# A change to a kernel

A Trainium2 kernel in raw Bass. Each change is traced through the code before it is run; then its result is given, and at the end why.

## The inputs

From the reference program:

~~~python
kernel_name = 'mk_macaron_d1_jaxref_r4_f59096'
_drawn_inputs = setup_inputs
def setup_inputs(seed: int=0):
    np.random.seed(seed)
    _w = jnp.asarray
    def _L0_attn_setup():
        import jax, jax.numpy as jnp
        import numpy as np
        B, S, D = (2, 512, 512)
        HQ = 16
        DH = D // HQ
        key = jax.random.key(seed)
        ks = jax.random.split(key, 9)
        sd = 1.0 / np.sqrt(D)
        return {'x': jax.random.normal(ks[0], (B, S, D), jnp.float32), 'Wq': jax.random.normal(ks[1], (D, D), jnp.float32) * sd, 'bq': jnp.zeros((D,), jnp.float32), 'Wk': jax.random.normal(ks[2], (D, DH), jnp.float32) * sd, 'bk': jnp.zeros((DH,), jnp.float32), 'Wv': jax.random.normal(ks[3], (D, DH), jnp.float32) * sd, 'bv': jnp.zeros((DH,), jnp.float32), 'Wo': jax.random.normal(ks[4], (D, D), jnp.float32) * sd, 'bo': jnp.zeros((D,), jnp.float32)}
    _L0_attn_in = _L0_attn_setup()
    def _L0_ffn_setup():
        import jax, jax.numpy as jnp
        import numpy as np
        TOPK = 6
        CAP = 256
        ROUTE_SCALE = 1.0
        key = jax.random.key(seed)
        k = jax.random.split(key, 6)
        B, T, C = (2, 512, 512)
        E, H, HS = (64, 64, 128)
        std = 0.01
        return {'x': jax.random.normal(k[0], (B, T, C), jnp.float32), 'w_gate': jax.random.normal(k[1], (C, E), jnp.float32) * std, 'w_shared_up': jax.random.normal(k[2], (C, 2 * HS), jnp.float32) * std, 'w_shared_down': jax.random.normal(k[3], (HS, C), jnp.float32) * std, 'w_up': jax.random.normal(k[4], (E, C, 2 * H), jnp.float32) * std, 'w_down': jax.random.normal(k[5], (E, H, C), jnp.float32) * std}
    _L0_ffn_in = _L0_ffn_setup()
    _d = {'L0_attn_x': _L0_attn_in['x'], 'L0_attn_Wq': _L0_attn_in['Wq'], 'L0_attn_bq': _L0_attn_in['bq'], 'L0_attn_Wk': _L0_attn_in['Wk'], 'L0_attn_bk': _L0_attn_in['bk'], 'L0_attn_Wv': _L0_attn_in['Wv'], 'L0_attn_bv': _L0_attn_in['bv'], 'L0_attn_Wo': _L0_attn_in['Wo'], 'L0_attn_bo': _L0_attn_in['bo'], 'L0_ffn_w_gate': _L0_ffn_in['w_gate'], 'L0_ffn_w_shared_up': _L0_ffn_in['w_shared_up'], 'L0_ffn_w_shared_down': _L0_ffn_in['w_shared_down'], 'L0_ffn_w_up': _L0_ffn_in['w_up'], 'L0_ffn_w_down': _L0_ffn_in['w_down']}
    _x0 = _d['L0_attn_x']
    _d['L0_attn_x'] = jax.random.normal(jax.random.fold_in(jax.random.key(seed), 1), (2, 2048, 512), dtype=_x0.dtype)
    del _x0
    return _d
def setup_inputs(seed=0):
    import zlib
    import numpy as np
    out = dict(_drawn_inputs(seed))
    spreads = {'L0_attn_bq': (0.0, 0.8),
     'L0_attn_bk': (0.0, 0.8),
     'L0_attn_bv': (0.0, 0.1),
     'L0_attn_bo': (0.0, 0.1)}
    factors = {'L0_ffn_w_gate': 8.0,
     'L0_ffn_w_shared_up': 8.0,
     'L0_ffn_w_shared_down': 8.0,
     'L0_ffn_w_up': 8.0,
     'L0_ffn_w_down': 8.0}
    for name, (base, spread) in spreads.items():
        noise = np.random.default_rng([zlib.crc32(name.encode()), seed]).standard_normal(out[name].shape)
        drawn = base * np.exp(spread * noise) if base else spread * noise
        out[name] = jnp.asarray(drawn.astype(out[name].dtype))
    for name, factor in factors.items():
        out[name] = (out[name] * factor).astype(out[name].dtype)
    return out
~~~

## The kernel

This version passes the check below. Parts that the changes do not touch are left out, as marked.

~~~python
from contextlib import ExitStack
import concourse.bass as bass
from concourse import mybir
F32 = mybir.dt.float32
F32R = mybir.dt.float32r
BF16 = mybir.dt.bfloat16
U32 = mybir.dt.uint32
ALU = mybir.AluOpType
ACT = mybir.ActivationFunctionType
X = mybir.AxisListType.X
P = 128
B, S, C = 2, 2048, 512
N = B * S
NT = N // P
# ... lines 15 to 22 left out
DH, HQ = 32, 16
HG = 4
QT = 512
STEPS = S // P
CHUNKS = N // QT
GPC = HQ // HG
GROUPS = CHUNKS * GPC
A = 32
def begin(eng, *sems):
    for s in sems:
        eng.sem_inc(s, A)
class Memory:
    def __init__(self, nc, ctx, tag):
        self.nc, self.ctx, self.tag, self.made = nc, ctx, tag, []
    def sb(self, name, shape, dt=F32):
        return self.ctx.enter_context(self.nc.sbuf_tensor(f"{self.tag}_{name}", shape, dt))
    def ps(self, name, shape, dt=F32):
        return self.ctx.enter_context(self.nc.psum_tensor(f"{self.tag}_{name}", shape, dt))
    def sem(self, name):
        self.made.append(self.nc.alloc_semaphore(f"{self.tag}_{name}"))
        return self.made[-1]
# ... lines 44 to 46 left out
    def sems(self, name, n):
        return [self.sem(f"{name}{i}") for i in range(n)]
def setup(nc, ctx):
    m = Memory(nc, ctx, "c")
    k = {
# ... lines 52 to 57 left out
        "place": m.sb("place", [P, CAP]),
        "below": m.sb("below", [P, NT]),
        "lane": m.sb("lane", [P, 1]),
        "table": m.sb("table", [P, E, HALVES], U32),
        "pool_on": m.sem("pool_on"),
        "dve_on": m.sem("dve_on"),
    }
    s_set = m.sem("set")
    with nc.Block() as block:
        @block.gpsimd
        def _(pool):
            begin(pool, s_set)
# ... lines 70 to 78 left out
            pool.iota(k["below"][:, :], pattern=[[P, NT]], base=-N, channel_multiplier=1,
# ... lines 80 to 83 left out
            pool.sem_inc(k["pool_on"], 1)
# ... lines 85 to 89 left out
            pool.sem_inc(k["pool_on"], 1)
    return k
def route(nc, tag, k, wts, x_d, xn_d, sums, copy_x):
# ... lines 93 to 95 left out
    row_view = xn_d[0:N, :].rearrange("(i t p) c -> i p t c", t=TURN, p=P)
    with ExitStack() as ctx:
# ... lines 98 to 135 left out
        s_x = m.sems("x", 2)
# ... lines 137 to 149 left out
        s_so = m.sems("so", 2)
# ... lines 151 to 161 left out
        with nc.Block() as block:
            @block.sync
            def _(sp):
                begin(sp, s_w, *s_x, *s_so, s_row, s_nil)
# ... lines 166 to 174 left out
                sp.dma_start(xn_d[N:N + P, :], zero[:, :]).then_inc(s_nil, 16)
                for part in sums:
                    sp.dma_start(part[N:N + P, :], zero[:, 0:C]).then_inc(s_nil, 16)
                for s in range(NT + TURN):
# ... lines 179 to 181 left out
                    if s < NT:
                        sp.wait_ge(s_sh, A + s + 1)
                        sp.dma_start(sums[1][s * P:(s + 1) * P, :], sh[:, s % 2, :]).then_inc(s_so[s % 2], 16)
# ... lines 185 to 188 left out
                    if j == 3 and copy_x and i < NTURN:
                        half = slice(i * TURN * P, (i + 1) * TURN * P)
                        sp.dma_start(sums[0][half, :].rearrange("(p n) c -> p (n c)", p=P),
# ... lines 192 to 197 left out
            def _(pool):
                begin(pool, s_rs, s_hot, s_zero)
                pool.memset(zero[:, :], 0.0).then_inc(s_zero, 1)
                def rsqrt(t):
                    pool.wait_ge(s_ve, A + t + 1)
                    pool.sem_inc(k["pool_on"], 1)
                    pool.wait_ge(s_xn, A + t - 1)
                    pool.sem_inc(k["pool_on"], 1)
                    pool.tensor_tensor(rstd[:, t % 2:t % 2 + 1], ve[:, t % 2:t % 2 + 1], k["half"][:, :], ALU.pow
                                       ).then_inc(s_rs, 1)
                def one_hots(t):
                    i, j = t // TURN, t % TURN
                    pool.wait_ge(s_pd, A + i + 1)
                    pool.sem_inc(k["pool_on"], 1)
                    pool.wait_ge(s_oh, A + t - 1)
                    pool.sem_inc(k["pool_on"], 1)
                    for q in range(TOPK):
                        ins = pool.tensor_scalar(hot[:, t % 2, q, :], k["place"][:, :], pos[i % 2][:, j, q:q + 1],
                                                 k["below"][:, t:t + 1], ALU.is_equal, ALU.mult)
# ... lines 217 to 223 left out
            def _(pe):
                begin(pe, s_tr, s_up, s_dn, s_pos, s_oh)
# ... lines 226 to 285 left out
            def _(act):
                begin(act, s_xT, s_sg, s_sh)
# ... lines 288 to 311 left out
            def _(dve):
                begin(dve, s_mo, s_ag, s_ve, s_sel, s_gs, s_xn, s_hs, s_mask, s_wd, s_pd, s_tab)
                def moments(t):
                    i, j = t // TURN, t % TURN
                    dve.wait_ge(s_x[i % 2], A + (i // 2 + 1) * 16)
                    dve.sem_inc(k["dve_on"], 1)
                    dve.bn_stats(stats[:, t % 2, :], xt[i % 2][:, j, :]).then_inc(s_mo, 1)
                def aggregate(t):
                    dve.wait_ge(s_mo, A + t + 1)
                    dve.sem_inc(k["dve_on"], 1)
                    dve.bn_aggr(mv[:, t % 4, :], stats[:, t % 2, :]).then_inc(s_ag, 1)
                def variance(t):
                    dve.wait_ge(s_ag, A + t + 1)
                    dve.wait_ge(s_rs, A + t - 1)
                    dve.tensor_scalar(ve[:, t % 2:t % 2 + 1], mv[:, t % 4, 1:2], EPS, None, ALU.add).then_inc(s_ve, 1)
                def normalise(t):
# ... lines 328 to 332 left out
                    dve.tensor_scalar(xn[:, t % RING, 0:C], xt[i % 2][:, j, :], mv[:, t % 4, 0:1],
                                      rstd[:, t % 2:t % 2 + 1], ALU.subtract, ALU.mult).then_inc(s_xn, 1)
                def gated(t):
                    h = t % 2
                    dve.wait_ge(s_sg, A + t + 1)
                    dve.tensor_tensor(gs[:, h, :], sg[:, h, :], pU[:, h, HS:2 * HS], ALU.mult).then_inc(s_gs, 1)
                def hidden(t):
# ... lines 340 to 342 left out
                    dve.tensor_tensor(hs[:, h, :], gs[:, h, :], pU[:, h, 0:HS], ALU.mult).then_inc(s_hs, 1)
                def select(i):
# ... lines 345 to 347 left out
                    for j in range(TURN):
                        dve.wait_ge(s_sel, base + (j + 1))
                        dve.sem_inc(k["dve_on"], 1)
                        dve.max_index(i8[:, j, :], v8[:, j, :], sc[i % 3][:, j, :]).then_inc(s_sel, 1)
                    dve.tensor_reduce(wsum[:, :], v8[:, :, 0:TOPK], X, ALU.add).then_inc(s_sel, 1)
# ... lines 353 to 361 left out
                def picks(i):
                    base = A + 1 + i * 16
                    dve.reciprocal(wrec[:, :], wsum[:, :]).then_inc(s_sel, 1)
# ... lines 365 to 369 left out
                    dve.tensor_tensor(own[:, :, :], sc[i % 3][:, :, :], mask[:, :, :], ALU.mult).then_inc(s_sel, 1)
                    with nc.allow_low_precision(reason="counts up to 32 are exact in bfloat16"):
                        dve.tensor_reduce(msum[:, :], mask[:, :, :].rearrange("p j e -> p e j"), X,
                                          ALU.add).then_inc(s_sel, 1)
# ... lines 374 to 377 left out
                def place(i):
                    base = A + 1 + i * 16
                    dve.wait_ge(s_pos, A + i + 1)
                    dve.tensor_tensor(
                        eqp[:, :, :, :], eq[i % 2][:, :, :, :],
                        pP[:, 0:TURN * E].rearrange("p (j e) -> p j e", e=E).unsqueeze(2)
                        .to_broadcast([P, TURN, TOPK, E]), ALU.mult).then_inc(s_sel, 1)
                    dve.wait_ge(s_sel, base + 14)
                    dve.tensor_tensor(cum[:, :], cum[:, :], msum[:, :], ALU.add).then_inc(s_sel, 1)
                    dve.wait_ge(s_sel, base + 15)
                    dve.wait_ge(s_hot, A + (i - 1) * TURN)
                    dve.tensor_reduce(pos[i % 2][:, :, :], eqp[:, :, :, :], X, ALU.add).then_inc(s_pd, 1)
# ... lines 390 to 416 left out
                dve.tensor_scalar(free[:, :, :], found, 0.0, k["lane"][:, :], ALU.is_equal, ALU.mult).then_inc(s_tab, 1)
# ... lines 418 to 422 left out
def experts(nc, tag, k, w_up, w_down, xn_d, sums):
# ... lines 424 to 428 left out
    with ExitStack() as ctx:
# ... lines 430 to 441 left out
        s_g = m.sems("g", RING)
        s_w = m.sems("w", 2)
        s_wd = m.sems("wd", 2)
        s_add = m.sems("add", 2)
# ... lines 446 to 452 left out
        s_dn = m.sems("dn", 2)
# ... lines 454 to 457 left out
        with nc.Block() as block:
# ... lines 459 to 471 left out
            def _(pool):
                def gather(e):
                    if e >= RING:
                        pool.wait_ge(s_ea, A + (e - RING + 1) * HALVES)
                        pool.sem_inc(k["pool_on"], 1)
                        pool.wait_ge(s_ed, A + (e - RING + 1) * HALVES)
                        pool.sem_inc(k["pool_on"], 1)
# ... lines 479 to 484 left out
                def add_rows(e):
                    for a in range(2):
# ... lines 487 to 490 left out
                        pool.sem_inc(k["pool_on"], 1)
                        if e > 0:
                            pool.wait_ge(s_add[a], e * (16 * HALVES))
                            pool.sem_inc(k["pool_on"], 1)
# ... lines 495 to 504 left out
                for a in range(2):
                    pool.wait_ge(s_add[a], PAIRS * (16 * HALVES))
                    pool.sem_inc(k["pool_on"], 1)
# ... lines 508 to 584 left out
            def _(dve):
# ... lines 586 to 591 left out
                def hidden(e):
                    dve.wait_ge(s_sg, A + e + 1)
                    dve.tensor_tensor(gs[:, :], sg[:, :], pU[e % 2][:, 0, :], ALU.mult).then_inc(s_gs, 1)
                    dve.wait_ge(s_gs, A + e + 1)
                    dve.wait_ge(s_dn[1], A + (e - 1) * HALVES)
                    dve.tensor_tensor(hid[e % 2][:, :], gs[:, :], pU[e % 2][:, 1, :], ALU.mult).then_inc(s_hid, 1)
# ... lines 598 to 616 left out
def combine(nc, tag, sums, out):
    with ExitStack() as ctx:
# ... lines 619 to 621 left out
        s_g = m.sems("g", RING)
        s_add = m.sem("add")
        s_out = m.sems("out", RING)
# ... lines 625 to 655 left out
def project(nc, tag, k, w, q_d, kT, v_sb, sums, xb_d):
    wq, bq, wk, bk, wv, bv, wo, bo = w
    NORM = 3
    RING = 4
    scale = float(DH) ** -0.5
    with ExitStack() as ctx:
        m = Memory(nc, ctx, tag)
        wq_sb = m.sb("wq", [P, CK, C])
        wk_sb = m.sb("wk", [P, CK, 3, DH])
        wv_sb = m.sb("wv", [P, CK, DH])
        bo_sb = m.sb("bo", [P, C])
        bq_sb = m.sb("bq", [P, GPC])
        bqs = m.sb("bqs", [P, GPC])
        bk_sb = m.sb("bk", [P, 1])
        bv_sb = m.sb("bv", [P, DH])
# ... lines 671 to 676 left out
        xT = [m.sb(f"xT{b}", [P, CK, QT]) for b in range(2)]
        q32 = [m.sb(f"q32{b}", [P, QT]) for b in range(2)]
        qhi = [m.sb(f"qhi{b}", [P, QT], F32R) for b in range(2)]
        qlo = [m.sb(f"qlo{b}", [P, QT], F32R) for b in range(2)]
        k32 = m.sb("k32", [P, QT])
        pT = m.ps("pT", [P, 2, CK, P])
        pQ = m.ps("pQ", [P, 2, QT])
        pK = m.ps("pK", [P, QT])
# ... lines 685 to 687 left out
        s_bq = m.sem("bq")
        s_g = m.sems("g", RING)
        s_xo = m.sems("xo", RING)
        s_add = m.sem("add")
# ... lines 692 to 707 left out
        s_q = m.sems("q", 2)
        q_view = q_d.rearrange("(c g l p) n -> c g l p n", c=CHUNKS, g=GPC, l=2)
# ... lines 710 to 714 left out
        with nc.Block() as block:
            @block.sync
            def _(sp):
                begin(sp, s_w, *s_q, *s_g, *s_xo)
                sp.dma_start(wq_sb[:, :, :], wq.rearrange("(k p) n -> p k n", p=P)).then_inc(s_w, 16)
                for r in range(3):
                    sp.dma_start(wk_sb[:, :, r, :], wk.rearrange("(k p) n -> p k n", p=P)).then_inc(s_w, 16)
                    sp.dma_start(bk_sb[r * DH:(r + 1) * DH, :], bk.rearrange("(n a) -> n a", a=1)).then_inc(s_w, 16)
                sp.dma_start(wv_sb[:, :, :], wv.rearrange("(k p) n -> p k n", p=P)).then_inc(s_w, 16)
                for g in range(GPC):
                    sp.dma_start(bq_sb[:, g:g + 1], bq[g * P:(g + 1) * P].rearrange("(n a) -> n a", a=1)).then_inc(s_w, 16)
                sp.dma_start(bo_sb[:, :], bo.rearrange("(a n) -> a n", a=1).to_broadcast([P, C])).then_inc(s_w, 16)
                sp.dma_start(bv_sb[:, :], bv.rearrange("(a n) -> a n", a=1).to_broadcast([P, DH])).then_inc(s_w, 16)
                def load(i):
                    sp.wait_ge(s_xo[i % RING], A + i // RING * 16)
                    for a in range(2):
                        src = sums[a][i * (TURN * P):(i + 1) * (TURN * P), :].rearrange("(t p) c -> p t c", p=P)
                        sp.dma_start(got[i % RING][a][:, :, :], src).then_inc(s_g[i % RING], 16)
                def store_x(i):
                    sp.wait_ge(s_xb, A + (i + 1) * TURN)
                    dst = xb_d[i * (TURN * P):(i + 1) * (TURN * P), :].rearrange("(t p) c -> p t c", p=P)
                    sp.dma_start(dst, got[i % RING][0][:, :, :]).then_inc(s_xo[i % RING], 16)
                def store_q(c):
                    for g in range(GPC):
                        sp.wait_ge(s_hi, A + c * GPC + (g + 1))
                        sp.dma_start(q_view[c, g, 0, :, :], qhi[g % 2][:, :].bitcast(F32)).then_inc(s_q[g % 2], 16)
                        sp.wait_ge(s_lo, A + c * GPC + (g + 1))
                        sp.dma_start(q_view[c, g, 1, :, :], qlo[g % 2][:, :].bitcast(F32)).then_inc(s_q[g % 2], 16)
                for i in range(3):
                    load(i)
                for i in range(NTURN):
# ... lines 746 to 749 left out
                    store_x(i)
# ... lines 751 to 753 left out
                for b in range(2):
                    sp.wait_ge(s_q[b], A + 32 * GROUPS // 2)
            @block.gpsimd
            def _(pool):
                begin(pool, s_rs)
                def rsqrt(t, n):
                    pool.wait_ge(s_ve, A + t + 1)
                    pool.sem_inc(k["pool_on"], 1)
# ... lines 762 to 768 left out
            def _(pe):
                begin(pe, s_tr, s_pq, s_pv, s_pk)
# ... lines 771 to 784 left out
                def values(t, j, b):
                    pe.wait_ge(s_vb, A + t - 1)
                    for c in range(CK):
                        ins = pe.matmul(pV[:, j % 2, 0:DH], xT[b][:, c, j * P:(j + 1) * P], wv_sb[:, c, :],
                                        start=c == 0, stop=c == CK - 1)
                    ins.then_inc(s_pv, 1)
                def keys(i, b):
                    pe.wait_ge(s_kh, A + i * 2)
                    for c in range(CK):
                        ins = pe.matmul(pK[0:3 * DH, :], wk_sb[:, c, :, :].rearrange("p r d -> p (r d)"),
# ... lines 795 to 807 left out
            def _(act):
                begin(act, s_xT, s_q32, s_hi, s_kh, s_bq)
                def queries(i, g):
# ... lines 811 to 815 left out
                    act.wait_ge(s_q[g % 2], A + (i * 2 + g // 2) * 32)
                    act.activation(qhi[g % 2][:, :], q32[g % 2][:, :], ACT.Copy).then_inc(s_hi, 1)
                def keys(i):
                    act.wait_ge(s_pk, A + i + 1)
                    act.activation(kT[0:3 * DH, bass.ds(i * QT, QT)], pK[0:3 * DH, :], ACT.Identity,
                                   bias=bk_sb[0:3 * DH, :]).then_inc(s_kh, 1)
                    act.wait_ge(s_kl, A + i)
                    act.activation(k32[2 * DH:3 * DH, :], pK[2 * DH:3 * DH, :], ACT.Identity,
                                   bias=bk_sb[2 * DH:3 * DH, :]).then_inc(s_kh, 1)
# ... lines 825 to 840 left out
            def _(dve):
                begin(dve, s_add, s_st, s_ve, s_xn, s_xb, s_vb, s_lo, s_kl, s_one)
                def x_tile(t):
                    return got[t // TURN % RING][0][:, t % TURN, :]
                def add_sums(t, i, j):
                    dve.wait_ge(s_g[i % RING], A + (i // RING + 1) * 32)
                    dve.tensor_tensor(x_tile(t), x_tile(t), got[i % RING][1][:, j, :], ALU.add).then_inc(s_add, 1)
                def moments(t, j):
                    dve.wait_ge(s_add, A + t + 1)
                    dve.sem_inc(k["dve_on"], 1)
                    dve.bn_stats(stats[:, j, :], x_tile(t)).then_inc(s_st, 1)
                def aggregate(t, j):
                    dve.wait_ge(s_st, A + t * 2 + 1)
                    dve.sem_inc(k["dve_on"], 1)
                    dve.bn_aggr(mv[:, j, :], stats[:, j, :]).then_inc(s_st, 1)
                def variance(t, j):
                    dve.wait_ge(s_st, A + t * 2 + 2)
                    dve.tensor_scalar(ve[:, j:j + 1], mv[:, j, 1:2], EPS, None, ALU.add).then_inc(s_ve, 1)
                def normalise(t, j):
                    dve.wait_ge(s_rs, A + t + 1)
                    dve.wait_ge(s_tr, A + t - TURN + 1)
                    dve.tensor_scalar(xn[:, j, :], x_tile(t), mv[:, j, 0:1], rstd[:, j:j + 1],
                                      ALU.subtract, ALU.mult).then_inc(s_xn, 1)
                def output_bias(t):
                    dve.wait_ge(s_xn, A + t + 1)
                    dve.tensor_tensor(x_tile(t), x_tile(t), bo_sb[:, :], ALU.add).then_inc(s_xb, 1)
                def query_low(i, g):
                    dve.wait_ge(s_hi, A + i * GPC + (g + 1))
                    dve.wait_ge(s_q[g % 2], A + (i * 2 + g // 2) * 32)
                    dve.tensor_tensor(qlo[g % 2][:, :], q32[g % 2][:, :], qhi[g % 2][:, :].bitcast(F32),
                                      ALU.subtract).then_inc(s_lo, 1)
                def values(t, j):
                    dve.wait_ge(s_pv, A + t + 1)
                    dve.tensor_tensor(v_sb[:, bass.ds(t, 1), :].rearrange("p a d -> p (a d)"),
                                      pV[:, j % 2, 0:DH], bv_sb[:, :], ALU.add).then_inc(s_vb, 1)
                def key_low(i):
                    dve.wait_ge(s_kh, A + i * 2 + 2)
                    part = kT[2 * DH:3 * DH, bass.ds(i * QT, QT)]
                    dve.tensor_tensor(part, k32[2 * DH:3 * DH, :], part.bitcast(F32), ALU.subtract).then_inc(s_kl, 1)
                def slot(t, i, j, b):
                    n = (j - NORM) % TURN
                    new, old, done = comes(t), comes(t - 1), comes(t - NORM)
                    if new:
                        add_sums(t, i, j)
                    if old:
# ... lines 886 to 888 left out
                    if old:
# ... lines 890 to 894 left out
                    if old:
# ... lines 896 to 900 left out
                dve.memset(kT[3 * DH:4 * DH, :].bitcast(F32), 0.0).then_inc(s_one, 1)
                dve.wait_ge(s_one, A + 1)
                dve.memset(kT[3 * DH:3 * DH + 2, :].bitcast(F32), 1.0).then_inc(s_one, 1)
                dve.wait_ge(s_w, A + 14 * 16)
                slots(slot, 2)
# ... lines 906 to 912 stand in the diff
        kT = m.sb("kT", [P, N], F32R)
        v_sb = m.sb("v", [P, NT, DH])
        project(nc, tag + "p", k, w, q_d, kT, v_sb, sums, xb_d)
        PROBS = 4
        HALF = HG * QT // 2
        BLOCKS = S // 512
# ... lines 919 to 936 stand in the diff
        pD = m.ps("pD", [P, QT])
        pM = m.ps("pM", [P, 3, 512])
        s_wo = m.sem("wo")
        s_q = m.sems("q", GPC)
        s_xl = m.sem("xl")
        s_xs = m.sem("xs")
        s_init = m.sem("init")
        s_sc = m.sem("sc")
# ... lines 945 to 953 stand in the diff
        s_mr = m.sem("mr")
        s_mx = m.sem("mx")
# ... lines 956 to 959 left out
        def o_raw(g):
            return o_new if g == 0 else o_n[g]
        def items_before(c, g):
            out = 0 if isinstance(c, int) and c == 0 else 4 * (c - 1) + (4 if g > 1 else 0)
            return ITEMS + ITEMS * (GPC * c + g) + out
        def chunks(body):
            def run(eng):
                body(0, 0)
                with eng.Fori(1, CHUNKS // 2 - 1) as c:
                    body(c, 0)
                body(CHUNKS // 2 - 1, 0)
                with eng.Fori(CHUNKS // 2, CHUNKS - 1) as c:
                    body(c, 1)
                body(CHUNKS - 1, 1)
            return run
# ... lines 975 to 981 stand in the diff
                        src = view[bass.ds(c, 1), g, low, :, :, :].rearrange("c d h n -> (c d) h n")
                        sp.dma_start(qT[g][row * DH:(row + 1) * DH, :, :].bitcast(F32), src).then_inc(s_q[g], 16)
                for g in range(GPC):
                    load(0, g)
                sp.dma_start(wo_sb[:, :, :], wo.rearrange("(g p) n -> p g n", p=P)).then_inc(s_wo, 16)
                xb_view = xb_d.rearrange("(c t p) n -> c p t n", t=HG, p=P)
                xo_view = x_out.rearrange("(c t p) n -> c p t n", t=HG, p=P)
                def load_x(c):
                    sp.dma_start(xo[:, :, :], xb_view[bass.ds(c, 1), :, :, :].rearrange("c p t n -> (c p) t n")
                                 ).then_inc(s_xl, 16)
                def store_x(c):
                    sp.wait_ge(s_mr, A + items_before(c + 1, 2))
# ... lines 994 to 999 stand in the diff
                        load(c, g)
                        if g == 1:
# ... lines 1002 to 1012 stand in the diff
                for g in range(GPC):
                    sp.wait_ge(s_q[g], A + 48 * CHUNKS)
                sp.wait_ge(s_wo, A + 16)
# ... lines 1016 to 1045 stand in the diff
                            normalise(c - 1, GPC - 1)
                chunks(body)(pool)
                normalise(CHUNKS - 1, GPC - 1)
            @block.scalar
            def _(act):
                begin(act, s_ex, s_dc, s_sha)
                def exponential(G, t, h):
                    act.wait_ge(s_sc, A + G * (STEPS * HG) + (4 * t + h + 1))
                    if h == 0:
                        act.wait_ge(s_pv, A + G * STEPS + (t - PROBS + 1))
                        act.wait_ge(s_pair, A + G * STEPS + 2 * ((t - PROBS) // 2 + 1))
                    at = (HG * t + h) % 3
                    act.activation(prob[t % PROBS][:, h * QT:(h + 1) * QT], pS[:, at, :], ACT.Exp).then_inc(s_ex, 1)
                def copy_shift(G, g, h):
                    if h == 2:
                        act.wait_ge(s_x, A + G + 1)
# ... lines 1062 to 1069 stand in the diff
                        G = GPC * c + g
                        first = g == 0 and isinstance(c, int) and c == 0
# ... lines 1072 to 1078 stand in the diff
                                copy_shift(G + 1, (g + 1) % GPC, h)
                            for h in range(HG):
                                exponential(G + 1, 0, h)
                for h in (2, 3):
                    copy_shift(0, 0, h)
                for h in range(HG):
                    exponential(0, 0, h)
                chunks(body)(act)
                copy_d(GROUPS - 1)
            @block.tensor
            def _(pe):
                begin(pe, s_sc, s_pv, s_sum, s_mp, s_x)
                def scores(G, g, t, h, batch):
                    at = (HG * t + h) % 3
                    if t or h == 3:
                        pe.wait_ge(s_ex, A + G * (STEPS * HG) + (HG * t + h - 2))
                    if t == 0 and h == 0:
                        pe.wait_ge(s_ex, A + G * (STEPS * HG))
                    if t == 0 and h < 2:
                        pe.wait_ge(s_shd, A + G * 2 + h + 1)
                    elif t == 0:
# ... lines 1100 to 1103 left out
                def maxima(base, r, n, g, batch, G):
                    unit, part = n // BLOCKS, n % BLOCKS
                    t, h = unit // HG, unit % HG
# ... lines 1107 to 1110 left out
                    key = batch * S + part * 512
                    pe.matmul(pM[:, r % 3, :], qT[g][0:3 * DH, h, t * P:(t + 1) * P], kT[0:3 * DH, key:key + 512],
                              start=True, stop=True).then_inc(s_mp, 1)
                def output(base, r, c, t):
                    pe.wait_ge(s_mr, A + base + max(r - 2, 0))
                    if t == 0:
                        pe.wait_ge(s_on, A + GPC * (c + 1))
                    for g in range(GPC):
                        ins = pe.matmul(pM[:, r % 3, :], o_n[g][:, t * P:(t + 1) * P], wo_sb[:, g, :],
                                        start=g == 0, stop=g == GPC - 1)
                    ins.then_inc(s_mp, 1)
                def transposed_shifts(G):
                    pe.wait_ge(s_shift, A + G + 1)
                    for t in range(HG):
                        ins = pe.transpose(pM[:, 2, t * P:(t + 1) * P],
                                           shift[:, t, :, :].rearrange("p h d -> p (h d)"), k["ident"][:, :])
                    ins.then_inc(s_x, 1)
                def values(G, t, batch):
                    pe.wait_ge(s_ex, A + G * (STEPS * HG) + HG * (t + 1))
                    if t == 0:
                        pe.wait_ge(s_oc, A + G)
                    for h in range(HG):
# ... lines 1133 to 1145 stand in the diff
                    static = isinstance(c, int)
                    last = static and c == CHUNKS - 1 and g == GPC - 1
                    first = static and c == 0 and g == 0
                    to_project = g == 1 and not (static and c == 0)
                    nxt = (g + 1) % GPC
                    ahead = 1 if static and c == CHUNKS // 2 - 1 and nxt == 0 else batch
                    base = items_before(c, g)
                    n = r = 0
                    if not last:
                        pe.wait_ge(s_q[nxt], A + 48 * (c + (2 if nxt == 0 else 1)))
                    for h in range(1, HG):
                        scores(G, g, 0, h, batch)
                        if not last:
                            maxima(base, r, n, nxt, ahead, G)
# ... lines 1160 to 1167 stand in the diff
                                maxima(base, r, n, nxt, ahead, G)
                                n, r = n + 1, r + 1
                        for _ in range(HG, more):
                            maxima(base, r, n, nxt, ahead, G)
                            n, r = n + 1, r + 1
                        if to_project and s in OUT_STEPS:
# ... lines 1174 to 1183 stand in the diff
                    for g in range(GPC):
                        group(c, g, batch)
                pe.wait_ge(s_q[0], A + 48)
                for n in range(ITEMS):
                    maxima(0, n, n, 0, 0, None)
                pe.wait_ge(s_init, 1)
                transposed_shifts(0)
# ... lines 1191 to 1197 stand in the diff
            @block.vector
            def _(dve):
                begin(dve, s_mr, s_mx, s_shift, s_shd, s_rec, s_oc)
                def maxima(base, r, n):
                    unit, part = n // BLOCKS, n % BLOCKS
                    dve.wait_ge(s_mp, A + base + r + 1)
                    dve.tensor_reduce(mx[:, unit, part:part + 1], pM[:, r % 3, :], X, ALU.max).then_inc(s_mr, 1)
                def output(base, r, c, t):
                    dve.wait_ge(s_mp, A + base + r + 1)
                    dve.wait_ge(s_xl, A + 16 * (c + 1))
                    dve.tensor_tensor(xo[:, t, :], xo[:, t, :], pM[:, r % 3, :], ALU.add).then_inc(s_mr, 1)
# ... lines 1209 to 1218 left out
                def copy_shift(G, g, h):
                    if h == 0:
                        dve.wait_ge(s_x, A + G + 1)
                    dve.tensor_copy(qT[g][3 * DH:4 * DH, h, :], pM[h * DH:(h + 1) * DH, 2, :]).then_inc(s_shd, 1)
# ... lines 1223 to 1233 stand in the diff
                    last = static and c == CHUNKS - 1 and g == GPC - 1
                    first = static and c == 0 and g == 0
                    to_project = g == 1 and not (static and c == 0)
                    base = items_before(c, g)
                    n = r = 0
                    for _ in range(0 if last else AT_HEAD):
                        maxima(base, r, n)
                        n, r = n + 1, r + 1
                    for s in range(STEPS):
                        for _ in range(0 if last else AT_STEP[s]):
                            maxima(base, r, n)
                            n, r = n + 1, r + 1
# ... lines 1246 to 1253 stand in the diff
                            copy_shift(G + 1, (g + 1) % GPC, h)
                    copy_o(c, g)
# ... lines 1256 to 1261 left out
                    maxima(0, n, n)
                make_shifts(0, ITEMS)
# ... lines 1264 to 1271 stand in the diff
                dve.wait_ge(s_mr, A + base + HG)
def program(nc, x_in, wq, bq, wk, bk, wv, bv, wo, bo, w_gate, w_su, w_sd, w_up, w_down, out):
    with ExitStack() as ctx:
        xn_d = nc.dram_tensor("xn_rows", (N + P, ROW), F32).ap()
# ... lines 1276 to 1287 stand in the diff
_INS = ['L0_attn_x', 'L0_attn_Wq', 'L0_attn_bq', 'L0_attn_Wk', 'L0_attn_bk', 'L0_attn_Wv', 'L0_attn_bv', 'L0_attn_Wo', 'L0_attn_bo', 'L0_ffn_w_gate', 'L0_ffn_w_shared_up', 'L0_ffn_w_shared_down', 'L0_ffn_w_up', 'L0_ffn_w_down']
_OUTS = [((B, S, C), 'float32')]
def kernel(**inputs):
# ... lines 1291 to 1296 left out
    for name in _INS:
        a = _np.ascontiguousarray(inputs[name])
        arrays[f"in_{name}_dram"] = a
        args.append(nc.dram_tensor(f"in_{name}_dram", a.shape, _mybir.dt.from_np(a.dtype), kind="ExternalInput").ap())
    for i, (shape, dtype) in enumerate(_OUTS):
        dt = _mybir.dt.from_np(_np.dtype(dtype))
        args.append(nc.dram_tensor(f"out_{i}_dram", shape, dt, kind="ExternalOutput").ap())
# ... lines 1304 to 1307 left out
~~~

## The check

Each version is built for the chip and then run in the instruction-level simulator with its race detector on. The run must end, and the outputs must be finite and agree with the reference within bounds. A version can fail by a data race, a semaphore race, a deadlock, NaN or inf, wrong values, a read of memory that it has not written, or a refusal by the build. The simulator fills memory that was never written with NaN and refuses most reads of bytes that still belong to an earlier tile. The race detector takes semaphore waits and drains, with what follows from them, as order. Queue order serves between TensorE's matmuls and transposes, except in the row-tile case below; on another engine it does not order a compute instruction's write after an earlier compute instruction's read, whatever the distance. It also counts as data races, when nothing orders them, two engines on one PSUM bank and 32-partition quadrant, reads included; two matmuls from different row tiles of one tiling mode into one bank and quadrant; and two Pool instructions in which different Q7 cores both read or both write the same 16 partitions, the cores being counted from each operand's start partition. A wait on an engine's compute instruction covers its earlier compute instructions. Most reads of SBUF or PSUM bytes last written under another tensor's name are refused, padding included.

## Change 1, to the kernel above

~~~diff
--- before.py
+++ after.py
@@ -906,7 +906,7 @@
                 dve.wait_ge(s_xb, A + NT)
                 dve.wait_ge(s_kl, A + NTURN)
                 dve.wait_ge(s_one, A + 2)
-def attention(nc, tag, k, w, q_d, sums, xb_d, x_out):
+def attention(nc, tag, k, w, q_d, d_d, sums, xb_d, x_out):
     wo = w[6]
     with ExitStack() as ctx:
         m = Memory(nc, ctx, tag)
@@ -919,18 +919,25 @@
         UNITS = HG * HG
         ITEMS = UNITS * BLOCKS
         AT_HEAD = 3
-        AT_STEP = (4, 5, 4, 5, 4, 5, 4, 5, 4, 4, 4, 5, 4, 4, 0, 0)
+        AT_STEP = (5, 4, 4, 4, 4, 4, 4, 4, 4, 4, 4, 4, 4, 4, 4, 0)
         OUT_STEPS = (4, 6, 10, 12)
-        RECIPROCALS = (5, 7, 9, 11)
+        SUM_STEPS = (4, 5)
+        COPY_STEP = 7
+        RECIPROCAL_STEP = 10
+        MOVED = 3
+        SPREAD = HG * QT // P
         wo_sb = m.sb("wo", [P, GPC, C])
         qT = [m.sb(f"qT{g}", [P, HG, QT], F32R) for g in range(GPC)]
         shift = m.sb("shift", [P, HG, HG, DH])
         mx = m.sb("mx", [P, UNITS, BLOCKS])
         prob = [m.sb(f"prob{b}", [P, HG * QT]) for b in range(PROBS)]
-        pair = [m.sb(f"pair{b}", [P, HG * QT]) for b in range(2)]
+        acc = [[m.sb(f"acc{b}{n}", [P, HG * QT]) for n in range(2)] for b in range(2)]
+        pair = [m.sb(f"pair{b}", [P, HG * QT]) for b in range(MOVED)]
         o_new = m.sb("o_new", [P, QT])
         o_n = [m.sb(f"o_n{g}", [P, QT]) for g in range(GPC)]
         d_sb = m.sb("d", [P, QT])
+        d_in = m.sb("d_in", [P, SPREAD])
+        d_rec = m.sb("d_rec", [P, QT])
         xo = m.sb("xo", [P, HG, C])
         pS = m.ps("pS", [P, 3, 512])
         pO = m.ps("pO", [P, QT])
@@ -945,9 +952,14 @@
         s_ex = m.sem("ex")
         s_pv = m.sem("pv")
         s_pair = m.sem("pair")
+        s_acc = m.sems("acc", 2)
         s_sum = m.sem("sum")
         s_dc = m.sem("dc")
+        s_do = m.sem("do")
+        s_di = m.sem("di")
         s_rec = m.sem("rec")
+        s_ro = m.sem("ro")
+        s_ri = m.sem("ri")
         s_oc = m.sem("oc")
         s_on = m.sem("on")
         s_mp = m.sem("mp")
@@ -975,7 +987,7 @@
         with nc.Block() as block:
             @block.sync
             def _(sp):
-                begin(sp, s_wo, *s_q, s_xl, s_xs)
+                begin(sp, s_wo, *s_q, s_xl, s_xs, s_do, s_di, s_ro, s_ri)
                 view = q_d.rearrange("(c g l h d) n -> c g l d h n", c=CHUNKS, g=GPC, l=2, h=HG)
                 def load(c, g):
                     for row, low in ((0, 0), (1, 1), (2, 0)):
@@ -994,6 +1006,23 @@
                     sp.dma_start(xo_view[bass.ds(c, 1), :, :, :].rearrange("c p t n -> (c p) t n"), xo[:, :, :]
                                  ).then_inc(s_xs, 16)
                     sp.wait_ge(s_xs, A + 16 * (c + 1))
+                def reciprocals(c, g):
+                    G = GPC * c + g
+                    sp.wait_ge(s_dc, A + G + 1)
+                    for h in range(HG):
+                        sp.dma_start(d_d[0, h:h + 1, :], d_sb[h * DH:h * DH + 1, :]).then_inc(s_do, 16)
+                    sp.wait_ge(s_do, A + 64 * (G + 1))
+                    sp.dma_start(d_in[:, :], d_d[0, :, :].rearrange("h (j k) -> (h j) k", k=SPREAD)
+                                 ).then_inc(s_di, 16)
+                    sp.wait_ge(s_rec, A + G + 1)
+                    sp.dma_start(d_d[1, :, :].rearrange("h (j k) -> (h j) k", k=SPREAD), d_in[:, :]
+                                 ).then_inc(s_ro, 16)
+                    sp.wait_ge(s_ro, A + 16 * (G + 1))
+                    sp.wait_ge(s_on, A + G)
+                    for h in range(HG):
+                        sp.dma_start(d_rec[h * DH:(h + 1) * DH, :], d_d[1, h:h + 1, :].to_broadcast([DH, QT])
+                                     ).then_inc(s_ri, 16)
+                    sp.wait_ge(s_ri, A + 64 * (G + 1))
                 def next_chunk(c):
                     for g in range(GPC):
                         sp.wait_ge(s_pv, A + (GPC * (c - 1) + (g + 1)) * STEPS)
@@ -1002,11 +1031,15 @@
                             if not (isinstance(c, int) and c == 1):
                                 store_x(c - 2)
                             load_x(c - 1)
+                        reciprocals(c - 1, g)
                 next_chunk(1)
                 with sp.Fori(2, CHUNKS) as c:
                     next_chunk(c)
-                store_x(CHUNKS - 2)
-                load_x(CHUNKS - 1)
+                for g in range(GPC):
+                    if g == 1:
+                        store_x(CHUNKS - 2)
+                        load_x(CHUNKS - 1)
+                    reciprocals(CHUNKS - 1, g)
                 sp.wait_ge(s_mr, A + items_before(CHUNKS - 1, GPC - 1) + HG)
                 sp.dma_start(xo_view[CHUNKS - 1, :, :, :], xo[:, :, :]).then_inc(s_xs, 16)
                 sp.wait_ge(s_xs, A + 16 * CHUNKS)
@@ -1016,30 +1049,45 @@
             @block.gpsimd
             def _(pool):
                 begin(pool, s_pair, s_on)
-                def add_pair(G, n):
+                def add_pair(c, g, n):
+                    G = GPC * c + g
+                    first = g == 0 and isinstance(c, int) and c == 0
                     for f in range(2):
                         pool.wait_ge(s_ex, A + G * (STEPS * HG) + (4 * (2 * n + 1) + 2 * (f + 1)))
                         pool.sem_inc(k["pool_on"], 1)
-                        if f == 0:
-                            pool.wait_ge(s_sum, A + G * (STEPS // 2) + (n - 1))
+                        if f == 0 and n < 2:
+                            pool.wait_ge(s_sum, A + (G - 1) * 2)
+                            pool.sem_inc(k["pool_on"], 1)
+                        if f == 0 and n >= 2 and not (first and n < 2 + MOVED):
+                            old = n - MOVED if n >= 2 + MOVED else n + 6 - MOVED
+                            pool.wait_ge(s_acc[old % 2], ((G if n >= 2 + MOVED else G - 1) * 3 + old // 2) * 16)
                             pool.sem_inc(k["pool_on"], 1)
                         part = slice(f * HALF, (f + 1) * HALF)
-                        pool.tensor_tensor(pair[n % 2][:, part], prob[2 * n % PROBS][:, part],
+                        to = acc[g % 2][n] if n < 2 else pair[(n - 2) % MOVED]
+                        pool.tensor_tensor(to[:, part], prob[2 * n % PROBS][:, part],
                                            prob[(2 * n + 1) % PROBS][:, part], ALU.add).then_inc(s_pair, 1)
+                    if n >= 2:
+                        pool.wait_ge(s_pair, A + G * STEPS + 2 * (n + 1))
+                        pool.sem_inc(k["pool_on"], 1)
+                        if n >= 4:
+                            pool.wait_ge(s_acc[n % 2], (G * 3 + (n // 2 - 1)) * 16)
+                            pool.sem_inc(k["pool_on"], 1)
+                        pool.dma_start(acc[g % 2][n % 2][:, :], pair[(n - 2) % MOVED][:, :], accum_op=ALU.add
+                                       ).then_inc(s_acc[n % 2], 16)
                 def normalise(c, g):
                     G = GPC * c + g
                     pool.wait_ge(s_oc, A + G + 1)
                     pool.sem_inc(k["pool_on"], 1)
-                    pool.wait_ge(s_rec, A + (G + 1) * 4)
+                    pool.wait_ge(s_ri, A + 64 * (G + 1))
                     pool.sem_inc(k["pool_on"], 1)
                     if g == 0 and not (isinstance(c, int) and c == 0):
                         pool.wait_ge(s_mr, A + items_before(c, 2))
                         pool.sem_inc(k["pool_on"], 1)
-                    pool.tensor_tensor(o_n[g][:, :], o_raw(g)[:, :], d_sb[:, :], ALU.mult).then_inc(s_on, 1)
+                    pool.tensor_tensor(o_n[g][:, :], o_raw(g)[:, :], d_rec[:, :], ALU.mult).then_inc(s_on, 1)
                 def body(c, batch):
                     for g in range(GPC):
                         for n in range(STEPS // 2):
-                            add_pair(GPC * c + g, n)
+                            add_pair(c, g, n)
                         if g > 0:
                             normalise(c, g - 1)
                         elif not (isinstance(c, int) and c == 0):
@@ -1062,8 +1110,8 @@
                     act.activation(qT[g][3 * DH:4 * DH, h, :], pM[h * DH:(h + 1) * DH, 2, :], ACT.Copy
                                    ).then_inc(s_sha, 1)
                 def copy_d(G):
-                    act.wait_ge(s_sum, A + (G + 1) * (STEPS // 2))
-                    act.wait_ge(s_on, A + G)
+                    act.wait_ge(s_sum, A + (G + 1) * 2)
+                    act.wait_ge(s_do, A + 64 * G)
                     act.activation(d_sb[:, :], pD[:, :], ACT.Copy).then_inc(s_dc, 1)
                 def body(c, batch):
                     for g in range(GPC):
@@ -1072,7 +1120,7 @@
                         for t in range(1, STEPS):
                             for h in range(HG):
                                 exponential(G, t, h)
-                            if t == 2 and not first:
+                            if t == COPY_STEP and not first:
                                 copy_d(G - 1)
                         if not (g == GPC - 1 and isinstance(c, int) and c == CHUNKS - 1):
                             for h in (2, 3):
@@ -1133,13 +1181,13 @@
                         ins = pe.matmul(pO[h * DH:(h + 1) * DH, :], v_sb[:, batch * STEPS + t, :],
                                         prob[t % PROBS][:, h * QT:(h + 1) * QT], start=t == 0, stop=t == STEPS - 1)
                     ins.then_inc(s_pv, 1)
-                def denominators(G, n):
-                    pe.wait_ge(s_pair, A + G * STEPS + 2 * (n + 1))
+                def denominators(G, g, n):
+                    pe.wait_ge(s_acc[n], (G + 1) * (3 * 16))
                     if n == 0:
                         pe.wait_ge(s_dc, A + G)
                     for h in range(HG):
                         ins = pe.matmul(pD[h * DH:(h + 1) * DH, :], k["ones32"][:, :],
-                                        pair[n % 2][:, h * QT:(h + 1) * QT], start=n == 0, stop=n == STEPS // 2 - 1)
+                                        acc[g % 2][n][:, h * QT:(h + 1) * QT], start=n == 0, stop=n == 1)
                     ins.then_inc(s_sum, 1)
                 def group(c, g, batch):
                     G = GPC * c + g
@@ -1160,8 +1208,6 @@
                             n, r = n + 1, r + 1
                     for s in range(STEPS):
                         more = 0 if last else AT_STEP[s]
-                        if s == STEPS - 1 and not last:
-                            transposed_shifts(G + 1)
                         for h in range(HG if s < STEPS - 1 else 0):
                             scores(G, g, s + 1, h, batch)
                             if h < more:
@@ -1174,10 +1220,10 @@
                             output(base, r, c - 1, OUT_STEPS.index(s))
                             r += 1
                         values(G, s, batch)
-                        if s == 1 and not first:
-                            denominators(G - 1, STEPS // 2 - 1)
-                        elif s >= 3 and s % 2:
-                            denominators(G, (s - 3) // 2)
+                        if s == STEPS - 1 and not last:
+                            transposed_shifts(G + 1)
+                        if s in SUM_STEPS and not first:
+                            denominators(G - 1, g - 1, SUM_STEPS.index(s))
                     if not last:
                         scores(G + 1, nxt, 0, 0, ahead)
                 def body(c, batch):
@@ -1191,7 +1237,8 @@
                 scores(0, 0, 0, 0, 0)
                 pe.wait_ge(s_wo, A + 16)
                 chunks(body)(pe)
-                denominators(GROUPS - 1, STEPS // 2 - 1)
+                for n in range(2):
+                    denominators(GROUPS - 1, GPC - 1, n)
                 base = items_before(CHUNKS - 1, GPC - 1)
                 for t in range(HG):
                     output(base, t, CHUNKS - 1, t)
@@ -1223,11 +1270,9 @@
                 def copy_o(c, g):
                     dve.wait_ge(s_pv, A + (GPC * c + g + 1) * STEPS)
                     dve.tensor_copy(o_raw(g)[:, :], pO[:, :]).then_inc(s_oc, 1)
-                def reciprocals(G, f):
-                    if f == 0:
-                        dve.wait_ge(s_dc, A + G + 1)
-                    part = d_sb[:, f * P:(f + 1) * P]
-                    dve.reciprocal(part, part).then_inc(s_rec, 1)
+                def reciprocals(G):
+                    dve.wait_ge(s_di, A + 16 * (G + 1))
+                    dve.reciprocal(d_in[:, :], d_in[:, :]).then_inc(s_rec, 1)
                 def group(c, g):
                     G = GPC * c + g
                     static = isinstance(c, int)
@@ -1246,8 +1291,8 @@
                         if to_project and s in OUT_STEPS:
                             output(base, r, c - 1, OUT_STEPS.index(s))
                             r += 1
-                        if s in RECIPROCALS and not first:
-                            reciprocals(G - 1, RECIPROCALS.index(s))
+                        if s == RECIPROCAL_STEP and not first:
+                            reciprocals(G - 1)
                     if not last:
                         make_shifts(G + 1, base + r)
                         for h in range(2):
@@ -1264,8 +1309,7 @@
                 for h in range(2):
                     copy_shift(0, 0, h)
                 chunks(body)(dve)
-                for f in range(4):
-                    reciprocals(GROUPS - 1, f)
+                reciprocals(GROUPS - 1)
                 base = items_before(CHUNKS - 1, GPC - 1)
                 for t in range(HG):
                     output(base, t, CHUNKS - 1, t)
@@ -1276,12 +1320,14 @@
         sums = [[nc.dram_tensor(f"sum{n}{a}", (N + P, C), F32).ap() for a in range(2)] for n in range(2)]
         xb_d = nc.dram_tensor("x_rows", (N, C), F32).ap()
         q_d = nc.dram_tensor("q_parts", (CHUNKS * GPC * 2 * P, QT), F32).ap()
+        d_d = nc.dram_tensor("d_parts", (2, HG, QT), F32).ap()
         x_rows = x_in.rearrange("b s c -> (b s) c")
         gates = (w_gate, w_su, w_sd)
         k = setup(nc, ctx)
         route(nc, "route0", k, gates, x_rows, xn_d, sums[0], True)
         experts(nc, "experts0", k, w_up, w_down, xn_d, sums[0])
-        attention(nc, "attention", k, (wq, bq, wk, bk, wv, bv, wo, bo), q_d, sums[0], xb_d, sums[1][0][0:N, :])
+        attention(nc, "attention", k, (wq, bq, wk, bk, wv, bv, wo, bo), q_d, d_d, sums[0], xb_d,
+                  sums[1][0][0:N, :])
         route(nc, "route1", k, gates, sums[1][0][0:N, :], xn_d, sums[1], False)
         experts(nc, "experts1", k, w_up, w_down, xn_d, sums[1])
         combine(nc, "combine", sums[1], out)
~~~

### Trace

1. The hunks in order.
- `attention` gains `d_d`.
- Constants: `AT_STEP` changes, `SUM_STEPS`, `COPY_STEP = 7`, `RECIPROCAL_STEP = 10`, `MOVED = 3`, `SPREAD = 16`. New SBUF: four `acc` tiles, a third `pair`, `d_in`, `d_rec`.
- New semaphores: `s_acc[0..1]`, `s_do`, `s_di`, `s_ro`, `s_ri`.
- SP `begin` covers the last four; `s_acc` starts at 0.
- SP `reciprocals`: `d_sb` to `d_d[0]` to `d_in` to `d_d[1]` to `d_rec`, called in `next_chunk` and the tail.
- Pool `add_pair` writes `acc` or `pair`, then an accumulating DMA; `normalise` reads `d_rec` after `s_ri`.
- ACT `copy_d` waits on `s_sum` and `s_do`, at t = 7.
- PE `denominators` reads `acc`; `transposed_shifts` moves behind `values(G, 15)`.
- DVE takes one reciprocal over `d_in`.
- DRAM `d_parts` of shape (2, 4, 512).

2. Space per partition. `kT` 16384, `v_sb` 4096, `wo_sb` 8192, `qT` 32768, `shift` 2048, `mx` 256, `prob` 32768, `acc` 32768, `pair` 24576, `o_new` 2048, `o_n` 8192, `d_sb` 2048, `d_in` 64, `d_rec` 2048, `xo` 8192: 176448 bytes, about 172 KiB. The Trainium skill, "SBUF — State Buffer", gives about 208 KiB usable. The `setup` tiles are partly left out. PSUM is unchanged.

3. Item count. The old `AT_STEP` sums to 36 + 25 = 61; the new one to 5 + 14·4 = 61. With `AT_HEAD = 3` that is `ITEMS = 64`. The items now reach s = 14, so `transposed_shifts` comes later. It waits `s_shift`, which DVE `make_shifts` raises after the last maxima; its body is left out. Bank `pM[:, 2]`: the next group's r = 2 follows `scores(.., 0, 3)`, whose wait on the ACT shift copies is left out. r = 0 and 1 use other banks. DVE `copy_o` follows the shift copies and needs `s_pv` from `values(G, 15)`, already issued ahead of the transposes: no cycle.

4. `s_acc` values. n = 2, 4, 6 raise `s_acc[0]`, n = 3, 5, 7 raise `s_acc[1]`; after DMA n of group G the value is (3G + n//2)·16. PE waits (G+1)·48, all three. Accumulates into one tile are chained: n = 4 waits (3G+1)·16 (n = 2), n = 6 waits (3G+2)·16, and likewise for n = 5, 7. Can two DMAs share a semaphore in flight? n = 2 of G+1 must follow n = 6 of G: its wait has `old = 2 + 6 - 3 = 5`, so `s_acc[1] >= (3G+2)·16` only. At n = 3, `old = 6`, but that comes after the DMA of n = 2 was issued.

5. Follow that gap. DMA(G, 6) lifts `s_acc[0]` from (3G+2)·16 to (3G+3)·16. DMA(G+1, 2) also increments `s_acc[0]`. What stands before its issue? Pool waits `s_ex` for group G+1 up to t = 5 (`4*(2*2+1) + 4 = 24`), `s_sum >= A + 2G` at n < 2 (denominators of G−1), and `s_acc[1]`. The denominators of G wait `s_acc[0] >= (G+1)·48` at PE step s = 4 and `s_acc[1]` at s = 5 of group G+1. Scores for t = s+1 are issued at the start of step s, so scores t = 5 are issued in s = 4 before `denominators(G, 0)`. The exponentials of t = 5 therefore need no PE instruction after that wait. ACT's own waits at t = 5: `s_pv >= t - 3 = 2`, and `s_pair >= 2*((1)//2+1) = 2`; `copy_d` comes only at t = 7. Pool `normalise(c, g-1)` at the end of group G waits on the chain of G−1, which covers DMAs of G−1 only. No printed line orders DMA(G+1, 2) after DMA(G, 6).

6. Does another wait close it? At n = 7 of G: `old = 4`, `s_acc[0] >= (3G+2)·16`, DMA 4; before the DMA, `s_acc[1] >= (3G+2)·16`, DMA 5. DMA(G, 7) uses the other semaphore and nothing waits for it before n = 4 of G+1. So with G = 0: DMA(0, 6) and DMA(1, 2) can both be in flight on `s_acc[0]`, standing at 32. PE's wait `s_acc[0] >= 48` and Pool's wait at n = 3 of group 1 (`old = 6`, value 48) can be met by DMA(1, 2) or a mixture. The Trainium skill, "DMA: Bandwidth & Descriptors", warns that two DMAs in flight on one semaphore let a wait pass before the earlier has landed, and that the same queue does not order their completion. This is a semaphore race, structural in the first group boundary.

7. The odd side. DMA(G+1, 3) against DMA(G, 7) on `s_acc[1]`: n = 3 waits `s_acc[0]` (`old = 6`), and n = 2 waited DMA 5 only. n = 3 needs exponentials of t = 7, whose scores are issued in s = 6, after `denominators(G, 1)` waited `s_acc[1] >= (G+1)·48` at s = 5. That wait is on the PE sequencer before those matmuls, so the odd side is ordered. The even side misses by one step.

8. Consequences for data. PE reads `acc[0][0]` after the ambiguous wait while DMA(0, 6) may still write it, and n = 3 of group 1 overwrites `pair[1]`, the source of DMA(0, 6) ((6−2)%3 = 1). These follow from the same wait. Other `pair` reuse: n = 5 writes `pair[0]` after DMA 2, n = 6 `pair[1]` after DMA 3, n = 7 `pair[2]` after DMA 4; correct. `acc[g%2]` rewritten in G was last read by denominators of G−2, covered by `s_sum >= A + 2(G−1)`.

9. The reciprocal chain. `d_sb` rewrite waits `s_do >= A + 64G`. `d_in` reload follows SP's `s_ro` wait of the previous group. `d_rec` rewrite waits `s_on >= A + G`. Each semaphore has its DMAs drained before the next group, except `s_di`, covered through `s_rec`. Layout: (h j) with 32 j and k = 16 gives 128 × 16, and returns the same way. `pD` reuse waits `s_dc >= A + G`. For g = 0, `acc[-1 % 2]` is `acc[1]`, matching g = 3. Values are right.

10. Deadlock. SP `load(c, g)` waits group G = 4(c−1)+g done, then `reciprocals(G)` needs steps in G+1, which need no later SP work: `qT[nxt]` for g = 2 is waited at the start of group g = 1... of chunk c, long after. For the chunk boundary, group (c−1, 3) waits `s_q[0]`, loaded earlier. `reciprocals(c−1, 3)` needs group (c, 0), whose `s_q[1]` is loaded. `load_x(c-1)` precedes its use in group (c, 1). No cycle appears.

11. Legality. The accumulating DMA is issued from GpSimd as required; SBUF to SBUF, fp32, no PSUM operand.

12. Weighing. Space, counts, layouts and the DRAM round trip close. The open fault is DMA(G+1, 2) issued without order after DMA(G, 6) on `s_acc[0]`, at the boundary of groups 0 and 1. The wait for 48 can be met by different increments; the data race on `acc[0][0]` and `pair[1]` comes after it. The forecast is a semaphore race, with a data race as second reading.

Verdict before the run: it fails with a semaphore race (chance of passing: 14 in 100).

### Result

The version failed with a semaphore race.

~~~text
SemaphoreRace: Pool (I-9399) increments semaphore 145:attention_acc0 from 48 to 64 and is not ordered after PE (I-17194)'s wait for it >= 48, which can be met by Pool (I-9359) (incremented it to 48) and also by this update: on hardware the wait may pass after either.
~~~

## Trying a fix

Steps 4 and 5 found it. I-9359 is DMA(0, 6), lifting `attention_acc0` to 48; I-9399 is DMA(1, 2), lifting it to 64; I-17194 is PE's `(G + 1) * (3 * 16)` wait. The guard `if n >= 4` leaves a group's first accumulates unchained; both need the wait.

~~~diff
--- before.py
+++ after.py
@@ -1070,5 +1070,5 @@
                         pool.wait_ge(s_pair, A + G * STEPS + 2 * (n + 1))
                         pool.sem_inc(k["pool_on"], 1)
-                        if n >= 4:
+                        if n >= 4 or not first:
                             pool.wait_ge(s_acc[n % 2], (G * 3 + (n // 2 - 1)) * 16)
                             pool.sem_inc(k["pool_on"], 1)
~~~

For n = 2 and 3 the wait becomes `G * 48`, so a group's first DMA on each semaphore follows all three of the previous group. Increments past 48 are then ordered after those that PE counted, and the `acc` and `pair` waits become exact. The awaited DMAs are issued earlier and need nothing later, so no cycle arises. Group 0 keeps its guard. A second fault in the DRAM chain or the moved transposes remains possible, but recounting shows none. Chance of passing: 84 in 100.

The patched version passed the check.

The run confirms that the wait closes the reported race and that no second fault shows in the simulator; it was not run on a chip. The patch cures the fault. "both need the wait" is false: by step 7, PE's wait on `s_acc[1]` at s = 5 already orders n = 3, so that half is redundant, and no run tested it alone. Given up is the overlap of DMA(G+1, 2) with DMA(G, 6).

## Why change 1 failed

The rule is that of a wait for at least a count of DMA increments: an increment that the wait did not count must be ordered after the wait or after the increments that it counted. Here the n = 2 DMA of the next group followed neither. Before the change `denominators` waited on `s_pair`, which Pool's own `tensor_tensor` instructions raise in queue order. The Trainium skill, "DMA: Bandwidth & Descriptors", states that a later DMA's completions can fill the count before the earlier one lands, so on a chip PE could read `acc[0][0]` unfinished (not run).

The trace in hindsight. Steps 4 and 5 decided it, and they hold. One sentence of step 6 is too wide: it says that nothing waits for DMA(G, 7) before n = 4 of G+1, but PE's second denominators wait comes ahead of n = 3, as step 7 itself finds; the verdict does not rest on it. Step 3 rested on left-out lines (`make_shifts`, the wait in `scores`); the patched version keeps those lines and passes, which settles that doubt for the simulator. Step 8 derives both hazards from one wait, but there are two: PE's wait guards the read of `acc[0][0]`, and Pool's own wait at n = 3, ambiguous in the same way, guards the overwrite of `pair[1]`. The patched version keeps Pool's wait, `s_acc[0]` at 48 for n = 3 of group 1, but issues DMA(1, 2) only once the count stands at 48, so the wait now means that DMA(0, 6) has landed.

To carry over. When DMAs of successive groups increment one semaphore and another engine waits for a group's total, check that the next group's first DMA is issued only after that wait or after the DMAs that it counts have completed; where it is not, add a wait for the previous total before the issue, or give each buffer in flight a semaphore of its own.
